# A change to a kernel

A Trainium2 kernel in Tile for eight cores. Each change is traced through the code before it is run; then its result is given, and at the end why.

## The inputs

From the reference program:

~~~python
kernel_name = 'mk_adj_resnorm_d2_adj_r2_974245'
_drawn_inputs = setup_float32
def setup_float32(seed: int=0):
    np.random.seed(seed)
    _w = jnp.asarray
    def _rec_inputs():
        import jax
        import jax.numpy as jnp
        _gk = jax.random.key(0)
        x = -0.0005207 + 1.001 * jax.random.normal(jax.random.fold_in(_gk, 1), (8192, 128), jnp.float32)
        _a = jax.random.bernoulli(jax.random.fold_in(_gk, 2), 0.000244141, (8192, 8192))
        _a = jnp.logical_or(_a, jnp.eye(8192, dtype=bool))
        _af = _a.astype(jnp.float32)
        _af = _af * jax.random.uniform(jax.random.fold_in(_gk, 3), (8192, 8192), jnp.float32, 0.05, 1)
        adj = _af
        return (x, adj)
    x, adj = _rec_inputs()
    def _L0_gnn_setup():
        import jax, jax.numpy as jnp
        import numpy as np
        ALPHA = 0.1
        N, F = (8192, 128)
        key = jax.random.key(0)
        k1, k2, k3 = jax.random.split(key, 3)
        x = jax.random.normal(k1, (N, F), dtype=jnp.float32)
        adj = jax.random.uniform(k2, (N, N), dtype=jnp.float32)
        h = jax.random.normal(k3, (N, F), dtype=jnp.float32)
        return {'x': x, 'adj': adj, 'h': h}
    _L0_gnn_all = _L0_gnn_setup()
    _L0_gnn_in = {k: v for k, v in _L0_gnn_all.items() if k in ('h',)}
    del _L0_gnn_all
    def _L1_gnn_setup():
        import jax, jax.numpy as jnp
        import numpy as np
        N = 6144
        F_IN = 128
        F_OUT = 128
        key = jax.random.key(0)
        k1, k2, k3, k4, k5, k6, k7 = jax.random.split(key, 7)
        stdv = 1.0 / np.sqrt(F_OUT)
        return {'feats': jax.random.normal(k1, (N, F_IN), dtype=jnp.float32), 'node_adj': jax.random.normal(k2, (N, N), dtype=jnp.float32), 'edge_adj': jax.random.normal(k3, (N, N), dtype=jnp.float32), 'node_weight': jax.random.uniform(k4, (2 * F_IN, F_OUT), dtype=jnp.float32, minval=-stdv, maxval=stdv), 'node_bias': jax.random.uniform(k5, (F_OUT,), dtype=jnp.float32, minval=-stdv, maxval=stdv), 'edge_weight': jax.random.uniform(k6, (F_IN, F_OUT), dtype=jnp.float32, minval=-stdv, maxval=stdv), 'edge_bias': jax.random.uniform(k7, (F_OUT,), dtype=jnp.float32, minval=-stdv, maxval=stdv)}
    _L1_gnn_all = _L1_gnn_setup()
    _L1_gnn_in = {k: v for k, v in _L1_gnn_all.items() if k in ('node_weight', 'node_bias', 'edge_weight', 'edge_bias')}
    del _L1_gnn_all
    return {'x': x, 'adj': adj, 'L0_gnn_h': _L0_gnn_in['h'], 'L1_gnn_node_weight': _L1_gnn_in['node_weight'], 'L1_gnn_node_bias': _L1_gnn_in['node_bias'], 'L1_gnn_edge_weight': _L1_gnn_in['edge_weight'], 'L1_gnn_edge_bias': _L1_gnn_in['edge_bias']}
def setup_float32(seed=0):
    import zlib
    import numpy as np
    out = dict(_drawn_inputs(seed))
    spreads = {}
    factors = {}
    for name, (base, spread) in spreads.items():
        noise = np.random.default_rng([zlib.crc32(name.encode()), seed]).standard_normal(out[name].shape)
        drawn = base * np.exp(spread * noise) if base else spread * noise
        out[name] = jnp.asarray(drawn.astype(out[name].dtype))
    for name, factor in factors.items():
        out[name] = (out[name] * factor).astype(out[name].dtype)
    return out
def setup_inputs():
    return {k: jnp.asarray(v).astype(jnp.bfloat16) for k, v in setup_float32(0).items()}
~~~

## The kernel

This version passes the check below.

~~~python
import contextlib
import numpy as np
import concourse.bass as bass
from concourse import mybir
from concourse.masks import make_identity
BF = mybir.dt.bfloat16
F32 = mybir.dt.float32
U32 = mybir.dt.uint32
ALU = mybir.AluOpType
ACT = mybir.ActivationFunctionType
ET = mybir.EngineType
GROUP = [list(range(8))]
IU = [(0, 0, 128), (1, 0, 128), (2, 0, 128), (3, 0, 96), (3, 96, 128)]
JU = [[0], [1], [2], [3], [4, 5], [6, 7]]
def input_shard_spec():
    s = ("core_a", "core_b", "hbm")
    return {"adj": (s, None), "L0_gnn_h": (s, None)}
def kernel(tc, ins, outs):
    nc = tc.nc
    x, adj, h = ins["x"], ins["adj"], ins["L0_gnn_h"]
    wn, bn = ins["L1_gnn_node_weight"], ins["L1_gnn_node_bias"]
    we, be = ins["L1_gnn_edge_weight"], ins["L1_gnn_edge_bias"]
    out = outs[0]
    V, S, T, G = nc.vector, nc.scalar, nc.tensor, nc.gpsimd
    pid = nc.sync.partition_id()
    adj_v = adj.rearrange("(g r k) (q m) -> k g q r m", g=4, r=32, k=8, q=4, m=2048)
    x_v = x.rearrange("(p c k) f -> p c (k f)", c=8, p=128, k=8)
    out_v = out.rearrange("(c p k) f -> p c k f", c=8, p=128, k=8)
    with contextlib.ExitStack() as es:
        const = es.enter_context(tc.sbuf_pool(name="const", bufs=1))
        xgp = es.enter_context(tc.sbuf_pool(name="xg", bufs=1))
        work = es.enter_context(tc.sbuf_pool(name="work", bufs=1))
        zps = es.enter_context(tc.psum_pool(name="zp", bufs=2))
        accs = es.enter_context(tc.psum_pool(name="acc", bufs=1))
        sgA = es.enter_context(tc.sbuf_pool(name="sgA", bufs=4))
        raw_stack = contextlib.ExitStack()
        rawp = raw_stack.enter_context(tc.sbuf_pool(name="raw", bufs=4))
        adjT = [const.tile([128, 8, 4, 256, 2], BF, name=f"adjT{u}") for u in range(4)]
        adjT32 = [t[:].rearrange("p c b i e -> p (c b i e)").bitcast(U32).rearrange(
            "p (cb g r) -> p cb g r", cb=32, g=8) for t in adjT]
        xs = xgp.tile([128, 8, 1024], BF, name="xs", offset=0)
        x1l = const.tile([128, 8, 128], BF, name="x1l")
        x1g = [const.tile([128, 8, len(ks), 128], BF, name=f"x1g{u}") for u, ks in enumerate(JU)]
        lh = const.tile([128, 2, 8, 128], BF, name="lh")
        res = const.tile([128, 8, 128], BF, name="res")
        wp_t = const.tile([128, 128], BF, name="wp")
        wn_t = const.tile([128, 128], BF, name="wn")
        we_t = const.tile([128, 128], BF, name="we")
        bias_b = const.tile([128, 2], BF, name="bias_b")
        bias = const.tile([128, 2], F32, name="bias")
        warm = const.tile([128, 128], BF, name="warm")
        eps1 = const.tile([128, 1], F32, name="eps1")
        eps2 = const.tile([128, 1], F32, name="eps2")
        id32 = const.tile([128, 128], F32, name="id32")
        idb = const.tile([128, 128], BF, name="idb")
        V.memset(warm[:], 0.0)
        S.preload_act_table_set("natural_log_exp_and_others")
        raws = {}
        def load(k, g):
            raw = rawp.tile([128, 2048], BF, name="raw")
            nc.sync.dma_start(out=raw[:], in_=adj_v[k, g])
            raws[k, g] = raw
        def load_lh(a, b):
            nc.sync.dma_start(out=lh[:, 0, a:b], in_=x[bass.ds(pid * 1024, 1024), :].rearrange("(p k) f -> p k f", k=8)[:, a:b])
            nc.sync.dma_start(out=lh[:, 1, a:b], in_=h.rearrange("(p k) f -> p k f", k=8)[:, a:b])
        for g in range(4):
            load(0, g)
        for c in range(8):
            if c == 6:
                load_lh(0, 2)
            nc.sync.dma_start(out=xs[:, c], in_=x_v[:, c])
        for k in range(1, 8):
            for g in range(4):
                load(k, g)
                if (k, g) == (2, 3):
                    load_lh(2, 8)
            if k == 5:
                nc.sync.dma_start(out=wp_t[:], in_=wn[0:128, :])
                nc.sync.dma_start(out=wn_t[:], in_=wn[128:256, :])
                nc.sync.dma_start(out=we_t[:], in_=we[:, :])
                nc.sync.dma_start(out=bias_b[:, 0:1], in_=bn.rearrange("(f o) -> f o", o=1))
                nc.sync.dma_start(out=bias_b[:, 1:2], in_=be.rearrange("(f o) -> f o", o=1))
        G.memset(eps1[:], 1e-5 / 0.81)
        G.memset(eps2[:], 1e-5)
        make_identity(nc, id32[:])
        G.tensor_copy(out=idb[:], in_=id32[:])
        def residual(a, b):
            for k in range(a, b):
                t = work.tile([128, 2, 128], F32, name="rt", tag="u")
                for n_, f in enumerate((1 / 0.9, 0.1 / 0.9)):
                    G.tensor_scalar(out=t[:, n_], in0=lh[:, n_, k], scalar1=f, scalar2=None, op0=ALU.mult)
                G.tensor_tensor(out=res[:, k], in0=t[:, 0], in1=t[:, 1], op=ALU.add)
        residual(0, 2)
        def transposes(k, gs=range(4)):
            u, ki = k // 2, k % 2
            for g in gs:
                r32 = raws[k, g][:].bitcast(U32).rearrange("p (r cb) -> p cb r", r=32, cb=32)
                V.transpose(out=adjT32[u][:, :, ki * 4 + g], in_=r32)
        zt = {}
        def ph1(k):
            u, ki = k // 2, k % 2
            zt[k] = zps.tile([128, 128], F32, name="z")
            for t in range(64):
                c, kk = t // 8, t % 8
                T.matmul(zt[k][:], lhsT=adjT[u][:, c, kk // 2, ki * 128:(ki + 1) * 128, kk % 2],
                         rhs=xs[:, c, kk * 128:(kk + 1) * 128], start=(t == 0), stop=False)
            T.matmul(zt[k][:], lhsT=idb[:], rhs=res[:, k], start=False, stop=True)
        def ph1_half(k, gh):
            u, ki = k // 2, k % 2
            if gh == 0:
                zt[k, "T"] = zps.tile([128, 128], F32, name="z")
            for t in range(64):
                c, kk = t // 8, t % 8
                T.matmul(zt[k, "T"][:, 64 * gh:64 * gh + 64], lhsT=xs[:, c, kk * 128:(kk + 1) * 128],
                         rhs=adjT[u][:, c, kk // 2, ki * 128 + 64 * gh:ki * 128 + 64 * gh + 64, kk % 2],
                         start=(gh == 0 and t == 0), stop=(gh == 1 and t == 63), skip_group_check=True)
        def ph1_turn(k):
            zT = work.tile([128, 128], F32, name="zT", tag="x2")
            S.copy(out=zT[:], in_=zt[k, "T"][:])
            zt[k] = zps.tile([128, 128], F32, name="z")
            T.matmul(zt[k][:], lhsT=idb[:], rhs=res[:, k], start=True, stop=False)
            T.matmul(zt[k][:], lhsT=zT[:], rhs=id32[:], start=False, stop=True)
        def small(tag):
            return work.tile([128, 1], F32, name=tag, bufs=2)
        def ln1(k):
            z = zt[k]
            junk = work.tile([128, 128], BF, name="junk")
            sm, nm, sq, lg, rs, nr = (small(t) for t in ("sm", "nm", "sq", "lg", "rs", "nr"))
            S.activation(out=junk[:], in_=z[:], func=ACT.Identity, accum_out=sm[:])
            S.mul(nm[:], sm[:], -1.0 / 128)
            S.activation(out=junk[:], in_=z[:], func=ACT.Square, bias=nm[:], accum_out=sq[:])
            S.activation(out=lg[:], in_=sq[:], func=ACT.Ln, scale=1.0 / 128, bias=eps1[:])
            S.activation(out=rs[:], in_=lg[:], func=ACT.Exp, scale=-0.5)
            S.activation(out=nr[:], in_=nm[:], func=ACT.Copy, scale=rs[:])
            S.activation(out=x1l[:, k], in_=z[:], func=ACT.Identity, scale=rs[:], bias=nr[:])
        def exchange(u):
            ks = JU[u]
            with tc.collective(replica_groups=GROUP, shared_outs=[x1g[u][:]], sems=1) as cc:
                (recv,) = cc.sems
                inc = cc.remote_dma_broadcast_einops(x1g[u][:], x1l[:, ks[0]:ks[0] + len(ks)], remote_sem=recv,
                                                     repeat="R (a b) k f -> S (R a) b k f", sizes={"a": 16, "b": 8})
                cc.wait_inc(recv, inc, acquire=[x1g[u][:]])
        acc = {}
        for i in range(4):
            w = 256 if i < 3 else 192
            a = accs.tile([128, 512], F32, name=f"ps{i}")
            acc[i, "p"], acc[i, "s"] = (a, 0), (a, w)
        a = accs.tile([128, 512], F32, name="e01")
        acc[0, "e"], acc[1, "e"] = (a, 0), (a, 256)
        a = accs.tile([128, 512], F32, name="e2")
        acc[2, "e"] = (a, 0)
        again = {(3, "e"): (acc[0, "e"][0], 0), (4, "p"): (acc[0, "p"][0], 0), (4, "s"): (acc[0, "p"][0], 64),
                 (4, "e"): (acc[2, "p"][0], 0)}
        acc.update(again)
        ed4 = acc[1, "p"][0]
        adjv = [t[:].rearrange("p c b (k i) e -> p c b k i e", k=2) for t in adjT]
        def width(i):
            return 2 * (IU[i][2] - IU[i][1])
        opened = set()
        def warmup(n):
            for _ in range(4 * n):
                T.matmul(acc[3, "p"][0][:, 0:128], lhsT=warm[:], rhs=warm[:], start=True, stop=True)
        def mm(i, nm, off, w, rhs, last):
            a, o = acc[i, nm]
            bank = (id(a), (i, nm) in again)
            st = bank not in opened
            opened.add(bank)
            out_ = a[:, o + off:o + off + rhs.free_size()]
            if len(rhs.shape) == 3:
                out_ = out_.rearrange("p (k i) -> p k i", k=2)
            T.matmul(out_, lhsT=w, rhs=rhs, start=st, stop=last, skip_group_check=True)
        sg = {}
        def signs(pool, i, js, c0, cs, ks):
            u, r0, r1 = IU[i]
            e0, n = js[0] % 2, len(js)
            w = 128 * len(ks) if ks else width(i)
            pt = pool.tile([128, cs, w, n], BF, name="pt")
            st = pool.tile([128, cs, w, n], BF, name="st")
            sg[i, js, c0, ks] = (pt, st)
            if r1 - r0 == 128:
                o = (ks[0] % 2) * 128 if ks else 0
                blk = adjT[u][:, c0:c0 + cs, js[0] // 2, o:o + w, e0:e0 + n]
                pv, sv = pt[:], st[:]
            else:
                blk = adjv[u][:, c0:c0 + cs, js[0] // 2, :, r0:r1].rearrange("p c k i e -> p c k (i e)")
                pv, sv = (t[:].rearrange("p c (k i) e -> p c k (i e)", k=2) for t in (pt, st))
            V.tensor_scalar(out=pv, in0=blk, scalar1=0.0, scalar2=None, op0=ALU.is_gt)
            V.tensor_scalar(out=sv, in0=blk, scalar1=0.0, scalar2=None, op0=ALU.is_lt)
        done_e = set()
        UJ = {k: (u, k - ks[0]) for u, ks in enumerate(JU) for k in ks}
        def x1w(c, kj):
            u, e = UJ[kj]
            return x1g[u][:, c, e]
        def edge(i, c, kj, ks=None):
            u, r0, r1 = IU[i]
            if ks is None:
                off, rhs = 0, adjv[u][:, c, kj // 2, :, r0:r1, kj % 2]
            else:
                off = (ks[0] % 2) * 128
                rhs = adjT[u][:, c, kj // 2, off:off + 128 * len(ks), kj % 2]
            mm(i, "e", off, x1w(c, kj), rhs, kj == 7 and c == 7)
        def edge_blocks(blocks):
            blocks = list(blocks)
            while blocks:
                ki, kj = blocks.pop(0)
                ks = [ki]
                if (ki ^ 1, kj) in blocks:
                    blocks.remove((ki ^ 1, kj))
                    ks = sorted([ki, ki ^ 1])
                for c in range(8):
                    edge(ki // 2, c, kj, ks)
                done_e.update((k, kj) for k in ks)
        def products(i, js, c0, cs, which, rows):
            for c in range(c0, c0 + cs):
                for e, kj in enumerate(js):
                    if "e" in which:
                        ks = [k for k in (2 * i, 2 * i + 1) if (k, kj) not in done_e] if i < 3 else None
                        if ks != []:
                            edge(i, c, kj, ks)
                    if "p" in which:
                        pt, st = sg[i, js, c0, rows]
                        o = (rows[0] % 2) * 128 if rows else 0
                        mm(i, "p", o, x1w(c, kj), pt[:, c - c0, :, e], c == 7 and kj == 7)
                        mm(i, "s", o, x1w(c, kj), st[:, c - c0, :, e], c == 7 and kj == 7)
        fin = {}
        def evac_ps(i):
            pb = work.tile([128, width(i)], BF, name=f"pb{i // 4}")
            nb = work.tile([128, width(i)], BF, name=f"nb{i // 4}")
            for t, nm in ((pb, "p"), (nb, "s")):
                a, o = acc[i, nm]
                S.copy(out=t[:], in_=a[:, o:o + width(i)])
            fin[i] = {"p": pb, "n": nb}
        def evac_e(i):
            eb = work.tile([128, width(i)], BF, name=f"eb{i // 4}")
            a, o = acc[i, "e"]
            S.copy(out=eb[:], in_=a[:, o:o + width(i)])
            fin[i]["e"] = eb
        def node_mm(i):
            nd = zps.tile([128, width(i)], F32, name="z")
            T.matmul(nd[:], lhsT=wp_t[:], rhs=fin[i]["p"][:], start=True, stop=False)
            T.matmul(nd[:], lhsT=wn_t[:], rhs=fin[i]["n"][:], start=False, stop=True)
            r = work.tile([128, width(i)], BF, name=f"r{i // 4}")
            V.tensor_scalar(out=r[:], in0=nd[:], scalar1=bias[:, 0:1], scalar2=bias[:, 1:2], op0=ALU.add, op1=ALU.max)
            fin[i]["r"] = r
        def edge_mm(i):
            w = width(i) // 2
            ed = zps.tile([128, 2, 128], F32, name="z")
            for k in range(2):
                sl = slice(k * w, (k + 1) * w)
                T.matmul(ed[0:w, k], lhsT=fin[i]["r"][:, sl], rhs=idb[:], start=True, stop=False)
                T.matmul(ed[0:w, k], lhsT=fin[i]["e"][:, sl], rhs=we_t[:], start=False, stop=True)
            fin[i]["ed"] = ed
        def rstd(mv, w, n):
            lg = work.tile([w, n], F32, name="lg2")
            rs = work.tile([w, n], F32, name="rs2")
            S.activation(out=lg[:], in_=mv[:, :, 1], func=ACT.Ln, bias=eps2[0:w])
            S.activation(out=rs[:], in_=lg[:], func=ACT.Exp, scale=-0.5)
            return rs
        def ln2_a(i):
            u_, r0, r1 = IU[i]
            w = r1 - r0
            u = work.tile([w, 2, 128], F32, name="u", tag="u")
            V.tensor_tensor(out=u[:], in0=fin[i]["ed"][0:w], in1=x1l[r0:r1, 2 * u_:2 * u_ + 2], op=ALU.add)
            bst = work.tile([w, 2, 6], F32, name="bst")
            mv = work.tile([w, 2, 2], F32, name="bmv")
            for k in range(2):
                V.bn_stats(out=bst[:, k], in_=u[:, k])
            for k in range(2):
                V.bn_aggr(out=mv[:, k], in_=bst[:, k])
            fin[i]["ln"] = (u, mv, rstd(mv, w, 2))
        def ln2_b(i):
            u, mv, rs = fin[i]["ln"]
            u_, r0, r1 = IU[i]
            x2 = work.tile([r1 - r0, 2, 128], BF, name="x2", tag="x2")
            for k in range(2):
                V.tensor_scalar(out=x2[:, k], in0=u[:, k], scalar1=mv[:, k, 0:1], scalar2=rs[:, k:k + 1],
                                op0=ALU.subtract, op1=ALU.mult)
            gather(i, x2[:], "R p k f -> S p R k f")
        def gather(i, x2, pattern, **kw):
            u_, r0, r1 = IU[i]
            g = gat[r0:r1, :, 2 * u_:2 * u_ + 2]
            with tc.collective(replica_groups=GROUP, shared_outs=[g], sems=1) as cc:
                (recv,) = cc.sems
                inc = cc.remote_dma_broadcast_einops(g, x2, remote_sem=recv, repeat=pattern, **kw)
                cc.wait_inc(recv, inc, acquire=[g])
            nc.sync.dma_start(out=out_v[r0:r1, :, 2 * u_:2 * u_ + 2], in_=g)
        def last_pre():
            T.matmul(ed4[0:64, 0:128], lhsT=fin[4]["r"][:], rhs=idb[:], start=True, stop=False, skip_group_check=True)
            for k in range(2):
                T.matmul(ed4[32 * k:32 * k + 32, 0:128], lhsT=idb[:, 96:128], rhs=x1l[:, 6 + k], start=False, stop=False,
                         skip_group_check=True)
        def last():
            evac_e(4)
            ed = ed4[0:64, 0:128]
            T.matmul(ed, lhsT=fin[4]["e"][:], rhs=we_t[:], start=False, stop=True, skip_group_check=True)
            bst = work.tile([64, 1, 6], F32, name="bst4")
            mv = work.tile([64, 1, 2], F32, name="bmv4")
            V.bn_stats(out=bst[:, 0], in_=ed)
            V.bn_aggr(out=mv[:, 0], in_=bst[:, 0])
            rs = rstd(mv, 64, 1)
            x2 = work.tile([64, 128], BF, name="x24", tag="junk")
            V.tensor_scalar(out=x2[:], in0=ed, scalar1=mv[:, 0, 0:1], scalar2=rs[:, 0:1], op0=ALU.subtract, op1=ALU.mult)
            gather(4, x2[:], "R (k p) f -> S p R k f", sizes={"k": 2, "p": 32})
        fill = {0: [(0, 0)], 1: [(1, 0)], 2: [(0, 1), (1, 1), (2, 0), (2, 1)],
                3: [(3, 0), (3, 1), (0, 2), (1, 2), (2, 2), (3, 2)],
                4: [(4, 0), (4, 1), (0, 3), (1, 3), (2, 3), (3, 3)],
                5: [(5, 0), (5, 1), (4, 2), (5, 2), (4, 3), (5, 3)],
                6: [(0, 4), (1, 4), (0, 5), (1, 5)], 7: [(2, 4), (3, 4), (2, 5), (3, 5)]}
        steps = [(0, (0,), 0, 8, "ps", (0,)), (0, (0,), 0, 8, "ps", (1,)), (0, (1,), 0, 4, "ps", None), (0, (1,), 4, 4, "ps", None)]
        steps += [(1, (0, 1), c0, 4, "ps", (k,)) for k in (2, 3) for c0 in (0, 4)]
        NE = len(steps)
        steps += [(i, (0, 1), c0, 8, "e", None) for i in (0, 1) for c0 in (0,)]
        for i, w in ((0, "pse"), (1, "pse"), (2, "pse"), (3, "pse"), (4, "ps"), (4, "e")):
            for js in ((0, 1), (2, 3), (4, 5), (6, 7))[i < 2:]:
                cs = 8 if i == 4 else 2
                steps += [(i, js, c0, cs, w, None) for c0 in range(0, 8, cs)]
        need = [s for s in steps if "p" in s[4]]
        st = dict(done=0, signed=0, cur=0)
        pos_of = {s[:3] + s[5:]: n_ for n_, s in enumerate(need)}
        todo = []
        def sign_to(n, pools):
            while st["signed"] < min(n, len(need)):
                signs(pools[st["signed"] % len(pools)], *need[st["signed"]][:4], need[st["signed"]][5])
                st["signed"] += 1
        def run_step(ahead):
            s = steps[st["done"]]
            i, js, c0, cs, w, rows = s
            if "p" in w:
                st["cur"] = pos_of[s[:3] + s[5:]] + 1
            sign_to(st["cur"] + ahead, (sgA, sgB))
            for t in [t for t in todo if t[0] <= st["done"]]:
                todo.remove(t)
                t[1]()
            products(*s)
            st["done"] += 1
            d = st["done"]
            if js[-1] == 7 and c0 + cs == 8:
                if w == "pse":
                    tasks = (0, evac_ps), (0, evac_e), (2, node_mm), (3, edge_mm), (5, ln2_a), (6, ln2_b)
                    if i == 3:
                        tasks = (0, evac_ps), (0, evac_e), (1, node_mm), (2, edge_mm), (3, ln2_a), (3, ln2_b)
                elif w == "ps":
                    tasks = (0, evac_ps), (2, node_mm), (4, lambda i: last_pre())
                else:
                    tasks = ()
                for dt, f in tasks:
                    todo.append((d + dt, lambda f=f, i=i: f(i)))
        with tc.manual_schedule(engines={ET.PE, ET.DVE, ET.Activation, ET.Pool}):
            warmup(24)
            def after(k):
                ln1(k)
                for u, ks in enumerate(JU):
                    if ks[-1] == k:
                        exchange(u)
            def early(n=1):
                for _ in range(n):
                    s = steps[st["done"]]
                    sign_to(st["done"] + 1, (sgA,))
                    products(*s)
                    st["done"] += 1
            transposes(0)
            sign_to(1, (sgA,))
            ph1(0)
            after(0)
            residual(2, 3)
            warmup(6)
            transposes(1)
            ph1_half(1, 0)
            edge_blocks([(0, 0)])
            early()
            ph1_half(1, 1)
            edge_blocks([(1, 0)])
            ph1_turn(1)
            after(1)
            residual(3, 5)
            early()
            transposes(2, (0, 1))
            transposes(2, (2, 3))
            ph1_half(2, 0)
            ph1_half(2, 1)
            edge_blocks([(2, 0)])
            ph1_turn(2)
            after(2)
            residual(5, 8)
            sign_to(4, (sgA,))
            edge_blocks([(0, 1), (1, 1), (2, 1)])
            early(2)
            transposes(3, (0, 1))
            sign_to(6, (sgA,))
            transposes(3, (2, 3))
            early(2)
            for k in range(3, 8):
                if k > 3:
                    transposes(k)
                ph1(k)
                after(k)
                edge_blocks(fill.get(k, ()))
            early(NE - st["done"])
            S.copy(out=bias[:, 1:2], in_=bias_b[:, 1:2])
            S.activation(out=bias[:, 0:1], in_=bias_b[:, 0:1], func=ACT.Identity, bias=bias[:, 1:2])
            gat = xgp.tile([128, 8, 8, 128], BF, name="gat", offset=0)
            raw_stack.close()
            sgB = es.enter_context(tc.sbuf_pool(name="sgB", bufs=4, reuse_waits="tile"))
            while st["done"] < len(steps):
                run_step(5)
            for t in todo:
                t[1]()
            last()
~~~

## The check

Each version is built for the chip and then run in the instruction-level simulator with its race detector on. The run must end, and the outputs must be finite and agree with the reference within bounds. A version can fail by a data race, a semaphore race, a deadlock, NaN or inf, wrong values, a read of memory that it has not written, or a refusal by the build. The simulator fills memory that was never written with NaN and refuses most reads of bytes that still belong to an earlier tile. Tile gives a tile its slot at its first write; tiles of one tag take their slots in the order in which the code first writes them, while other ready work may be reordered; a deadlock over slots is found when the kernel is built.

## Change 1, to the kernel above

~~~diff
--- before.py
+++ after.py
@@ -84,13 +84,11 @@
         G.memset(eps2[:], 1e-5)
         make_identity(nc, id32[:])
         G.tensor_copy(out=idb[:], in_=id32[:])
-        def residual(a, b):
-            for k in range(a, b):
-                t = work.tile([128, 2, 128], F32, name="rt", tag="u")
-                for n_, f in enumerate((1 / 0.9, 0.1 / 0.9)):
-                    G.tensor_scalar(out=t[:, n_], in0=lh[:, n_, k], scalar1=f, scalar2=None, op0=ALU.mult)
-                G.tensor_tensor(out=res[:, k], in0=t[:, 0], in1=t[:, 1], op=ALU.add)
-        residual(0, 2)
+        def residual(E, a):
+            t = work.tile([128, 2, 128], F32, name="rt", tag="u")
+            E.tensor_scalar(out=t[:], in0=lh[:, 1, a:a + 2], scalar1=0.1 / 0.9, scalar2=None, op0=ALU.mult)
+            E.scalar_tensor_tensor(out=res[:, a:a + 2], in0=lh[:, 0, a:a + 2], scalar=1 / 0.9, in1=t[:], op0=ALU.mult, op1=ALU.add)
+        residual(G, 0)
         def transposes(k, gs=range(4)):
             u, ki = k // 2, k % 2
             for g in gs:
@@ -345,7 +343,7 @@
                     tasks = ()
                 for dt, f in tasks:
                     todo.append((d + dt, lambda f=f, i=i: f(i)))
-        with tc.manual_schedule(engines={ET.PE, ET.DVE, ET.Activation, ET.Pool}):
+        with tc.manual_schedule(engines={ET.PE, ET.DVE, ET.Activation, ET.Pool, ET.SP}):
             warmup(24)
             def after(k):
                 ln1(k)
@@ -362,7 +360,6 @@
             sign_to(1, (sgA,))
             ph1(0)
             after(0)
-            residual(2, 3)
             warmup(6)
             transposes(1)
             ph1_half(1, 0)
@@ -372,16 +369,15 @@
             edge_blocks([(1, 0)])
             ph1_turn(1)
             after(1)
-            residual(3, 5)
             early()
             transposes(2, (0, 1))
             transposes(2, (2, 3))
+            residual(V, 2)
             ph1_half(2, 0)
             ph1_half(2, 1)
             edge_blocks([(2, 0)])
             ph1_turn(2)
             after(2)
-            residual(5, 8)
             sign_to(4, (sgA,))
             edge_blocks([(0, 1), (1, 1), (2, 1)])
             early(2)
@@ -392,6 +388,8 @@
             for k in range(3, 8):
                 if k > 3:
                     transposes(k)
+                if k in (4, 6):
+                    residual(V, k)
                 ph1(k)
                 after(k)
                 edge_blocks(fill.get(k, ()))
~~~

### Trace

1. Hunks in order.
   - Hunk 1 rewrites `residual`. It now takes an engine `E` and a start `a`, writes one `rt` tile (tag "u", pool `work`, `bufs=1`) and fills `res[:, a:a+2]`. Five instructions for two k become two. `residual(G, 0)` replaces `residual(0, 2)`.
   - Hunk 2 adds `ET.SP` to `manual_schedule`.
   - Hunks 3 and 4 remove `residual(2, 3)`, `residual(3, 5)` and `residual(5, 8)` from Pool, and insert `residual(V, 2)` after `transposes(2, (2, 3))`.
   - Hunk 5 inserts `residual(V, k)` for k = 4 and 6, between `transposes(k)` and `ph1(k)`.
   No PSUM bank changes, no printed semaphore changes, and no tile size grows.

2. Shapes and arithmetic of the new body. `t` is `[128, 2, 128]` F32. `lh[:, 1, a:a + 2]` is 128 partitions by 2 by 128 bf16, as is `lh[:, 0, a:a + 2]`, and `res[:, a:a + 2]` has the same shape. The first instruction gives t = h·(0.1/0.9). The second gives (x·(1/0.9)) + t, written to bf16. The old code formed x/0.9 and h·0.1/0.9 in F32 and added them into bf16. The sum is the same up to fp32 rounding. Index 0 of `lh` is x and index 1 is h, as `load_lh` writes them, so the operands are not swapped.

3. Is the instruction legal on both engines? All operands lie in SBUF and start at partition 0, so Pool touches no PSUM, and the VectorE hazard for two SBUF inputs in different quadrants does not arise. The one open place is `G.scalar_tensor_tensor`. The Trainium skill does not say whether GpSimd has this form. It names `scalar_tensor_tensor` only in a list of VectorE instructions, and nothing there excludes Pool. This remains a small chance of a build refusal.

4. Which k are covered before use?
   - a = 0 gives k = 0 and 1. `ph1(0)` and `ph1_turn(1)` read `res[:, 0]` and `res[:, 1]`.
   - a = 2 gives k = 2 and 3. `ph1_turn(2)` is written after `residual(V, 2)`, and `ph1(3)` is later still.
   - a = 4 runs at k = 4 before `ph1(4)`. It also serves k = 5, where the `if k in (4, 6)` test skips.
   - a = 6 serves k = 6 and 7.
   All eight slices are written once, each before its read in program order, so the matmul on `idb` and `res[:, k]` gets its RAW wait. No read of unwritten `res` remains.

5. Are the `lh` bytes loaded? `load_lh(0, 2)` comes at c == 6 of the `xs` loop and covers 0 and 1. `load_lh(2, 8)` follows `load(2, 3)` and covers 2 to 7, all that `residual(V, 2)`, `(V, 4)` and `(V, 6)` read. Could DVE now stall on a load that needs DVE itself? With four raw slots, `load(2, 3)` reuses the slot of `raws[1, 3]`, freed by `transposes(1)`. That is earlier on DVE. `residual(V, 2)` sits after `transposes(2, (2, 3))`, which already needed `load(2, 3)`. The `lh` DMAs stand directly behind that load and wait for no raw slot, so there is no cycle. This placement closes none.

6. Tag "u" with one slot. First writes run in the order `residual(G, 0)`, `(V, 2)`, `(V, 4)`, `(V, 6)`, then `u` in `ln2_a` for i = 0 to 3. The tile of `(V, 2)` waits until Pool's second instruction has read its `t`. Pool's residual depends only on `lh[:, :, 0:2]`, a load needing no slot freed inside the block. `(V, 4)` waits on `(V, 2)`, its predecessor on the same queue. Then `ln2_a(0)` waits on the last VectorE read of `(V, 6)`. A VectorE read straight after a VectorE write needs a semaphore, as the Trainium skill warns that DRAIN does not make it safe. The two instructions in `residual` share `t`, and that RAW wait is generated from tracked accesses. No race.

7. DVE ordering against PE after the insertions. DVE runs `transposes(2)`, `residual(V, 2)`, two more signs, `transposes(3, (0, 1))`, then `sign_to(6)`. Signs 5 and 6 need `sgA` slots released by products of steps 0 and 1 on PE. Those products need `x1g[0]` and ph1 results from before. The PE instruction that waits for the new DVE work is `ph1_turn(2)`, which waits only for work already ahead of sign 5. For k = 4, `residual(V, 4)` waits for nothing on PE. No added cycle on DVE or PE.

8. Pool loses three blocks. Every wait on their output went through `res`, now written by VectorE. Does anything else depend on Pool being held? `idb` and `id32` are still made before the block. Nothing is orphaned.

9. `ET.SP`: what lies on SP inside the block? The printed SP instructions there are the `out_v` DMAs in `gather`, one per i in the order 0, 1, 2, 3, 4. All loads are traced before the block. Each `out_v` DMA needs its own gather's arrival, and gathers follow all loads, whose last raw slots are freed by `transposes(6)`. `gat` is created after the transposes, and no load waits on an output store. Program order among these stores agrees with their data order.

10. Could the exchanges put something on SP? Which engine carries `remote_dma_broadcast_einops`, its ready signals and `wait_inc` is not printed. If the trigger of `exchange(0)` were on SP and held behind all 32 loads, a cycle would follow: `load(4, 2)` needs `transposes(3, (2, 3))`, which stands behind sign 5, which needs products of step 0, which need `x1g[0]`. That requires both an SP trigger and pre-block loads being pinned ahead of block instructions. The printed lines show neither. If loads may interleave with the block, an SP trigger in program order is harmless: `exchange(0)` needs `ln1(0)` only, and `exchange(1)` needs `ln1(1)`.

11. Gather against the old `xs` bytes: `gat` shares offset 0 with `xs`, and its first writes wait for the last `ph1(7)` reads. In-order SP can only delay a ready signal, not advance it past that release. No new stale read arises.

12. Weighing. Values, coverage, slot order and load order all close. The riskiest new access is the `lh[:, :, 2:4]` read by `residual(V, 2)` on DVE. It is closed by `load_lh(2, 8)` directly after `load(2, 3)`, and by its place after `transposes(2, (2, 3))`. What remains is the effect of `ET.SP` on unseen exchange instructions, where a deadlock would be the failure, and then a refusal of the Pool form. The forecast is that the version passes.

Verdict before the run: it passes the check (chance of passing: 68 in 100).

### Result

The version was refused by the build.

~~~text
ValueError: I-233: Engine Pool is invalid for TensorScalarPtr instruction. Must be DVE. A scalar_tensor_tensor runs only on the Vector engine (DVE), and the compiler refuses the program. Use nc.vector.scalar_tensor_tensor
~~~

## Trying a fix

Step 3 left this open: the message's `TensorScalarPtr` on `Pool` is `E.scalar_tensor_tensor` under `residual(G, 0)`; the other three calls pass `V`. This pair needs VectorE too, placed behind `transposes(0)` and before `ph1(0)`, so the wait for `lh` does not hold the transposes.

~~~diff
--- before.py
+++ after.py
@@ -89,5 +89,4 @@
             E.tensor_scalar(out=t[:], in0=lh[:, 1, a:a + 2], scalar1=0.1 / 0.9, scalar2=None, op0=ALU.mult)
             E.scalar_tensor_tensor(out=res[:, a:a + 2], in0=lh[:, 0, a:a + 2], scalar=1 / 0.9, in1=t[:], op0=ALU.mult, op1=ALU.add)
-        residual(G, 0)
         def transposes(k, gs=range(4)):
             u, ki = k // 2, k % 2
@@ -359,4 +358,5 @@
             transposes(0)
             sign_to(1, (sgA,))
+            residual(V, 0)
             ph1(0)
             after(0)
~~~

No `scalar_tensor_tensor` is left on Pool. `load_lh(0, 2)` needs no slot that DVE must free, so the new DVE wait closes no cycle, and `res[:, 0:2]` is written before `ph1(0)` reads it. Tile sizes stay. The refusal came during the build, so slot order and `ET.SP` are still untested: a deadlock through unprinted exchange instructions on SP is the main risk left. A pass is more likely than not. Chance of passing: 72 in 100.

The patched version passed the check.

The run confirms that the refusal is gone and that no further fault shows in the check; the version was not run on a chip. The patch cures the fault by moving the first pair from Pool to VectorE. "This pair needs VectorE too" overstates: only the fused instruction does, and `G.tensor_scalar` with `G.tensor_tensor` could have stayed on Pool. Of the transposes, the new wait on `lh` spares only `transposes(0)`; `transposes(1)` and all later ones stand behind it.

## Why change 1 failed

The rule that decides the case is the build's own: a `scalar_tensor_tensor` runs only on the Vector engine. Operand shapes, memory and order play no part. Before the change the Pool body of `residual` used `G.tensor_scalar` for the two products and `G.tensor_tensor` for the sum, so it asked Pool for no fused form.

On a chip. The build refuses this version, so no program exists and nothing reaches a chip.

The trace in hindsight. Step 3 went wrong. It asked the right question about `G.scalar_tensor_tensor`, then closed it on silence: "nothing there excludes Pool", leaving "a small chance of a build refusal". Legality was assumed because no rule was seen to forbid it.

The printed code gave a hint. The earlier Pool body spent separate instructions on a multiply followed by an add, and the change was the first to put the fused form on `G`. Step 12 then ranked the refusal below an unseen deadlock, though a refusal needs no particular schedule.

Step 1 also miscounts: the old helper issued three instructions per k, so six for two k, not "Five".

`ET.SP`, the other suspicion (steps 9 and 10), is unchanged in the patched version. Its run shows no deadlock from it.

To carry over. When a helper takes the engine as an argument, check every instruction in its body against every engine passed in, and count a fused `scalar_tensor_tensor` on GpSimd as refused.
